# A change to a kernel

A Trainium2 kernel in Tile. Each change is traced through the code before it is run; then its result is given, and at the end why.

## The inputs

From the reference program:

~~~python
kernel_name = 'mk_gnn_ffn_d1_gnn_r16_7a6314'
~~~

The reference program's inputs, by name, type and shape:

~~~text
x: float32 [3125, 256]
src: int32 [103125]
dst: int32 [103125]
L0_gnn_W1: float32 [256, 256]
L0_gnn_b1: float32 [256]
L0_gnn_W2: float32 [256, 256]
L0_gnn_b2: float32 [256]
L0_gnn_prelu_a: float32 []
L0_ffn_gate_w: float32 [256, 8]
L0_ffn_gate_b: float32 [8]
L0_ffn_W1: float32 [8, 256, 512]
L0_ffn_b1: float32 [8, 512]
L0_ffn_W2: float32 [8, 512, 256]
L0_ffn_b2: float32 [8, 256]
~~~

## The kernel

This version passes the check below. Parts that the changes do not touch are left out, as marked.

~~~python
from contextlib import ExitStack
import concourse.bass as bass
import concourse.tile as tile
from concourse import mybir
from concourse.masks import make_identity
from concourse._compat import with_exitstack
F32 = mybir.dt.float32
FR = mybir.dt.float32r
BF = mybir.dt.bfloat16
I32 = mybir.dt.int32
AF = mybir.ActivationFunctionType
ALU = mybir.AluOpType
AX = mybir.AxisListType
PSUM = bass.MemoryType.PSUM
DRAM = bass.MemoryType.DRAM
P = 128
EPS = 1e-5
N = 3125
D = 256
NT = 25
NR = N - 24 * P
NE = 103125
WIN = 6446
CR = 101
# ... lines 25 to 32 stand in the diff
    ctx: ExitStack,
    tc: tile.TileContext,
    x: bass.AP,
    src: bass.AP,
    dst: bass.AP,
    gnn_W1: bass.AP,
    gnn_b1: bass.AP,
    gnn_W2: bass.AP,
    gnn_b2: bass.AP,
    prelu_a: bass.AP,
    gate_w: bass.AP,
    gate_b: bass.AP,
    ffn_W1: bass.AP,
    ffn_b1: bass.AP,
    ffn_W2: bass.AP,
    ffn_b2: bass.AP,
    out: bass.AP,
):
    nc = tc.nc
    N, D = x.shape
    NE = src.shape[0]
    E, _, H = ffn_W1.shape
    KD = D // P
    KH = H // P
    NT = -(-N // P)
    NP = NT * P
    NF = N // P
    REM = N - NF * P
    G = 8
    NG = -(-NE // (P * G))
    C = NG * G
    S = G * P
    EF = NE // C
    ER = NE - EF * C
    BIG = float(2 * S)
    PAD_KEY = NP * NP
    assert (NP + 1) * NP < 1 << 24 and 2 * S + 1 < NP and 0 < ER and EF == P - 1
    const = ctx.enter_context(tc.tile_pool(name="const", bufs=1))
    keep = ctx.enter_context(tc.tile_pool(name="keep", bufs=1))
    dram = ctx.enter_context(tc.tile_pool(name="dram", bufs=1, space=bass.MemoryType.DRAM))
    A = dram.tile([(NP + 1) * NP, 1], F32, name="A")
    A_rows = A.rearrange("(r c) o -> r (c o)", c=NP)
    def rows_of(t):
        return min(P, N - t * P)
    def bcast(ap, n):
        return bass.AP(tensor=ap.tensor, offset=ap.offset, ap=[[0, P], [1, n]])
    ident = const.tile([P, P], F32, name="ident")
    make_identity(nc, ident)
    eps = const.tile([P, 1], F32, name="eps")
    nc.vector.memset(eps, EPS)
    lnx = keep.tile([P, NT, D], F32, name="lnx")
    xw = keep.tile([P, NT, D + 1], F32, name="xw")
    acc = keep.tile([P, NT, D + 1], F32, name="acc")
    inv_h = keep.tile([P, NT], F32, name="inv_h")
    inv_n = keep.tile([P, NT], F32, name="inv_n")
    scat = ExitStack()
    sp = scat.enter_context(tc.tile_pool(name="sp", bufs=1))
    sw = scat.enter_context(tc.tile_pool(name="sw", bufs=3))
    xp = scat.enter_context(tc.tile_pool(name="xp", bufs=3))
    ps_row = scat.enter_context(tc.tile_pool(name="ps_row", bufs=2, space=bass.MemoryType.PSUM))
    ps_a = scat.enter_context(tc.tile_pool(name="ps_a", bufs=2, space=bass.MemoryType.PSUM))
    src_i = sp.tile([P, C], I32, name="src_i")
    dst_i = sp.tile([P, C], I32, name="dst_i")
    nc.vector.memset(src_i, 0)
    nc.vector.memset(dst_i, NP)
    for t_i, e in ((src_i, src), (dst_i, dst)):
        nc.sync.dma_start(t_i[0:EF, :], e[0 : EF * C].rearrange("(p c) -> p c", c=C))
        nc.sync.dma_start(t_i[EF:P, 0:ER], e[EF * C : NE].rearrange("(o c) -> o c", o=1))
    zero = sp.tile([P, NP], F32, name="zero")
    nc.gpsimd.memset(zero, 0.0)
    for t in range(NT):
        eng = nc.sync if t % 2 else nc.scalar
        eng.dma_start(A_rows[t * P : (t + 1) * P, :], zero)
    nc.sync.dma_start(A_rows[NP : NP + 1, :], zero[0:1, :])
    wT = []
    for i, W in enumerate((gnn_W1, gnn_W2)):
        w = sp.tile([P, KD, D], F32, name=f"gw{i}")
        nc.scalar.dma_start(w, W.rearrange("(c p) i -> p c i", p=P))
        pw = ps_a.tile([P, KD, D], F32, name="pw", tag="pa")
        for c in range(KD):
# ... lines 113 to 115 left out
        nc.scalar.copy(wt, pw)
        wT.append(wt)
    gb = []
    for i, b in enumerate((gnn_b1, gnn_b2)):
        t = const.tile([P, D], F32, name=f"gb{i}")
        nc.scalar.dma_start(t, bcast(b, D))
        gb.append(t)
# ... lines 123 to 136 left out
    nc.gpsimd.iota(spare_i, pattern=[[0, NG], [1, G]], base=PAD_KEY + 1, channel_multiplier=G)
# ... lines 138 to 143 left out
    nc.gpsimd.iota(m_i, pattern=[[1, LW]], base=-(S - P), channel_multiplier=-1)
# ... lines 145 to 161 left out
    def project(t, h, wt, work, psum):
# ... lines 163 to 166 left out
        nc.scalar.copy(hT, pt)
# ... lines 168 to 170 left out
        nc.scalar.copy(xw[:, t, 0:D], px)
    def load_rows(eng, o, t):
# ... lines 173 to 175 left out
        eng.dma_start(o[0:r, :], x[t * P : t * P + r, :])
# ... lines 177 to 182 left out
    def keys_row(g):
        pr = ps_row.tile([P, G, P], F32, name="pr")
        for c in range(G):
            nc.tensor.transpose(
                pr[:, c, :], key[:, g * G + c : g * G + c + 1].to_broadcast([P, P]), ident
            )
        return pr.rearrange("p c q -> p (c q)")
    before = []
    for g in range(NG):
# ... lines 192 to 207 left out
        for c in range(G):
# ... lines 209 to 223 left out
            now.append(d)
        before = now
    scat.close()
    last_scatters = before
    ffw = ctx.enter_context(tc.tile_pool(name="ffw", bufs=1))
    W1 = ffw.tile([P, E, KD, H], F32, name="W1")
    W2 = ffw.tile([P, E, KH, D], F32, name="W2")
# ... lines 231 to 236 left out
    ) as ps_p:
        TG = 4
        groups = [list(range(a, min(a + TG, NT))) for a in range(0, NT, TG)]
        def conv(layer):
            wd = D + 1 if layer == 0 else D
            for h in range(NT):
# ... lines 243 to 251 left out
                def turned(g):
# ... lines 253 to 255 left out
                    at = atp.tile([P, TG, P], F32, name="at")
                    nc.scalar.copy(at[:, : len(g), :], pt[:, : len(g), :])
# ... lines 258 to 286 left out
        for e in range(E):
            nc.scalar.dma_start(W1[:, e], ffn_W1[e].rearrange("(k p) h -> p k h", p=P))
            nc.scalar.dma_start(W2[:, e], ffn_W2[e].rearrange("(k p) d -> p k d", p=P))
# ... lines 290 to 298 left out
    wk = ctx.enter_context(tc.tile_pool(name="wk", bufs=3))
    blk = ctx.enter_context(tc.tile_pool(name="blk", bufs=2))
    ps_s = ctx.enter_context(tc.tile_pool(name="ps_s", bufs=2, space=bass.MemoryType.PSUM))
# ... lines 302 to 304 left out
    nc.gpsimd.iota(tri_i, pattern=[[-1, E], [1, E]], base=0, channel_multiplier=0)
# ... lines 306 to 308 left out
    def prepare(ts):
# ... lines 310 to 312 left out
        for j, t in enumerate(ts):
# ... lines 314 to 323 left out
            xf = wk.tile([P, D], F32, name="xf")
            layernorm(xf, acc[:, t, :D], wk)
            pt = ps_s.tile([P, KD, P], F32, name="pt2", tag="pss")
            for k in range(KD):
                nc.tensor.transpose(pt[:, k, :], xf[:, k * P : (k + 1) * P], ident)
            nc.scalar.copy(xfT[:, :, j, :], pt)
# ... lines 330 to 335 left out
        nc.vector.tensor_reduce(red[:, :n], lg, AX.X, ALU.max)
        nc.vector.tensor_tensor(lg, lg, red[:, :n, None].to_broadcast([P, n, E]), op=ALU.subtract)
        nc.scalar.activation(lg, lg, AF.Exp)
        nc.vector.tensor_reduce(red[:, :n], lg, AX.X, ALU.add)
        nc.vector.reciprocal(red[:, :n], red[:, :n])
        nc.vector.tensor_tensor(lg, lg, red[:, :n, None].to_broadcast([P, n, E]), op=ALU.mult)
        rank = blk.tile([P, TB, E], F32, name="rank")
        for j in range(n):
            p_f = logits[:, j, None, :].to_broadcast([P, E, E])
            p_e = logits[:, j, :, None].to_broadcast([P, E, E])
# ... lines 346 to 351 left out
            nc.vector.tensor_reduce(rank[:, j, :], gt, AX.X, ALU.add)
        cw = blk.tile([P, TB, E], F32, name="cw")
        nc.vector.scalar_tensor_tensor(cw[:, :n, :], rank[:, :n, :], 2.0, lg, op0=ALU.is_lt, op1=ALU.mult)
        for j, t in enumerate(ts):
            pc = ps_s.tile([E, P], F32, name="pc", tag="pss")
            nc.tensor.transpose(pc, cw[:, j, :], ident)
            cwT = wk.tile([E, P], F32, name="cwT")
            nc.scalar.copy(cwT, pc)
# ... lines 360 to 363 left out
    def experts(ts, xfT, cw):
        n = len(ts)
        w = n * P
        for e in range(E):
# ... lines 368 to 377 left out
            for j, t in enumerate(ts):
                py = ps_y.tile([P, D], F32, name="py")
                for f in range(KH):
                    nc.tensor.matmul(
                        py, hT[:, f, j * P : (j + 1) * P], W2[:, e, f, :],
# ... lines 383 to 402 left out
def _main(ctx, tc, nc, a, out, seen):
    def pool(name, bufs, side="left", **kw):
        return tc.tile_pool(name=name, bufs=bufs, side=side, **kw)
    def apart(now, before, why):
        for o in before:
            tc.declare_no_dep(now.ins, o.ins, reason=why)
        before.append(now)
# ... lines 410 to 413 left out
    AT = dram.tile([NT * P, NT * P], BF, name="AT")
    dn = dram.tile([NT * P], F32, name="dn")
    lnd = dram.tile([N, D], F32, name="lnd")
    LROWS = 7 * NT * P + SLOTS * P
# ... lines 418 to 436 left out
    nc.vector.tensor_copy(xH[:, :, D : D + 2], one[:, None, :].to_broadcast([P, NT, 2]))
    iw = s1.enter_context(pool("iw", 1))
    identb = iw.tile([P, P], BF, name="identb")
# ... lines 440 to 456 left out
    nc.gpsimd.iota(h0r, pattern=[[2, P]], base=0, channel_multiplier=0, allow_small_or_imprecise_dtypes=True)
    h0s = first.tile([CR, P], F32, name="h0s")
    nc.gpsimd.iota(h0s, pattern=[[1, P]], base=0, channel_multiplier=0, allow_small_or_imprecise_dtypes=True)
    off = first.tile([CR, 13], F32, name="off")
    nc.gpsimd.iota(off, pattern=[[-256, 13]], base=0, channel_multiplier=0, allow_small_or_imprecise_dtypes=True)
    h0 = iw.tile([P, 13, 2], F32, name="h0")
    nc.gpsimd.iota(h0, pattern=[[256, 13], [1, 2]], base=0, channel_multiplier=2,
                   allow_small_or_imprecise_dtypes=True)
    nc.gpsimd.iota(h0[:, 12, :], pattern=[[1, 2]], base=3072, channel_multiplier=1,
# ... lines 466 to 469 left out
    R = {}
    def find(b0, b1):
# ... lines 472 to 478 left out
        nc.vector.tensor_tensor(lt, pf[:, :, 0:64], h0[:, b0:b1, 0:1].to_broadcast([P, nb, 64]), op=ALU.is_lt)
        nc.vector.tensor_reduce(cnt[:, b0:b1], lt, AX.X, ALU.add)
# ... lines 481 to 484 left out
    def fetch(b):
        k, ng, base = batch_of(b)
# ... lines 487 to 498 left out
    def norm_a(c):
        xt = first.tile([P, 5, D], F32, name="xt", bufs=2)
        xts[c] = xt
        if c < 20:
            eng = nc.scalar if c % 10 else nc.sync
            eng.dma_start(xt, a["x"][c * P : (c + 5) * P].rearrange("(t p) d -> p t d", p=P))
# ... lines 505 to 515 left out
    def norm_b(c):
# ... lines 517 to 522 left out
        for t in range(c, c + 5):
# ... lines 524 to 531 left out
            nc.scalar.copy(xH[0:r, t, 0:D], ln[0:r])
# ... lines 533 to 537 left out
    iol = iw.tile([P, P], BF, name="iol")
    nc.gpsimd.iota(iol, pattern=[[1, P]], base=0, channel_multiplier=0, allow_small_or_imprecise_dtypes=True)
    ioc = iw.tile([P, 50], BF, name="ioc")
    nc.gpsimd.iota(ioc, pattern=[[1, 50]], base=0, channel_multiplier=0, allow_small_or_imprecise_dtypes=True)
# ... lines 542 to 545 left out
    def keys(b):
        k, ng, base = batch_of(b)
        src = R[b][0:ng, 0, :]
        dst = R[b][0:ng, 1, :]
        sq = wk.tile([P, P], F32, name="sq")
        nc.scalar.activation(sq[0:ng], dst, AF.Square, scale=8.0, bias=qb[0:ng, b : b + 1])
        nb = wk.tile([P, P], I32, name="nb")
        nc.vector.tensor_scalar(nb[0:ng], src, 1.0 / 128, -63.5 / 128, op0=ALU.mult, op1=ALU.add)
        kk = wk.tile([P, 2, P], BF, name="kk")
        nc.vector.scalar_tensor_tensor(kk[0:ng, 0], nb[0:ng], -128.0, src, op0=ALU.mult, op1=ALU.add)
        nc.vector.scalar_tensor_tensor(kk[0:ng, 1], nb[0:ng], 2.0, sq[0:ng], op0=ALU.mult, op1=ALU.add)
        pk = ps_k.tile([P, 2, P], BF, name="pkk", tag="pk")
        for j in range(2):
            nc.tensor.transpose(pk[:, j, 0:ng], kk[0:ng, j, :], identb[0:ng, 0:ng])
        k2 = wk.tile([P, 2, P, 2], BF, name="k2")
        nc.scalar.copy(k2[:, :, 0:ng, :], pk[:, :, 0:ng, None].to_broadcast([P, 2, ng, 2]))
        return k2
    def build(b, k2, step):
        k, ng, base = batch_of(b)
        ab = afp.tile([P, NT, 2, P], FR, name="ab")
        if k == 1:
            nc.vector.tensor_copy(ab[:, :, 0, :], one[:, 1:2, None].to_broadcast([P, NT, P]))
        for g0 in range(0, ng, G):
            n = min(G, ng - g0)
            ohl = ohp.tile([P, G, P], BF, name="ohl")
            nc.vector.tensor_tensor(
                ohl[:, 0:n].rearrange("p g (a b) -> p g a b", b=2),
                iol.rearrange("p (a b) -> p a b", b=2)[:, None, :, :].to_broadcast([P, n, 64, 2]),
                k2[:, 0, g0 : g0 + n, None, :].to_broadcast([P, n, 64, 2]), op=ALU.is_equal,
            )
            ohc = ohp.tile([P, G, 50], BF, name="ohc")
            nc.vector.tensor_tensor(
                ohc[:, 0:n].rearrange("p g (a b) -> p g a b", b=2),
                ioc.rearrange("p (a b) -> p a b", b=2)[:, None, :, :].to_broadcast([P, n, 25, 2]),
                k2[:, 1, g0 : g0 + n, None, :].to_broadcast([P, n, 25, 2]), op=ALU.is_equal,
# ... lines 581 to 586 left out
            if k == 2:
                q0 = g0 % 64
                av = ab[:, :, g0 // 64, :].rearrange("p n (k g) -> p n k g", k=2)[:, :, :, q0 : q0 + n]
                nc.scalar.copy(av.rearrange("p n k (h g) -> p n k h g", g=8), pv)
            else:
                for h in range((n + 7) // 8):
                    m = min(8, n - 8 * h)
                    nc.scalar.copy(ab[:, :, 0, g0 + 8 * h : g0 + 8 * h + m], pv[:, :, 0, h, 0:m])
# ... lines 595 to 613 left out
    def split_ef(t, m, pe, work):
        bi = binv[0:m, t : t + 1]
        if pe.shape[1] > D:
            nc.scalar.copy(deg_e[0:m, t : t + 1], pe[0:m, D : D + 1])
# ... lines 618 to 638 left out
    for b in range(13):
        def step(i, ab):
# ... lines 641 to 653 left out
            if i == 3:
                mms.append(gather1(2 * b, ab))
            if i == 7:
                mms.append(gather1(2 * b + 1, ab))
# ... lines 658 to 663 left out
    def spread(c0, w, g):
        ab = abp.tile([P, 2560], BF, name="ab2").rearrange("p (t n) -> p t n", t=5)
        nc.sync.dma_start_transpose(ab[:, :, 0:w], AT[c0 : c0 + w, g * 640 : g * 640 + 640])
        ar = arp.tile([P, 2560], FR, name="ar2").rearrange("p (t n) -> p t n", t=5)
        for q in range(5):
            nc.scalar.copy(ar[:, q, 0:w], ab[:, q, 0:w])
# ... lines 670 to 682 left out
    for i in range(2):
# ... lines 684 to 686 left out
        nc.scalar.copy(wt[:, 0], wf)
        nc.vector.tensor_tensor(wt[:, 1], wf, wt[:, 0], op=ALU.subtract)
        wT.append(wt)
# ... lines 690 to 698 left out
    nc.vector.tensor_copy(ones, one[:, 0:1].to_broadcast([P, P]))
# ... lines 700 to 702 left out
    nc.gpsimd.iota(fill[:, :, 1], pattern=[[1, LROWS // P]], base=0, channel_multiplier=LROWS // P)
# ... lines 704 to 709 left out
    def to_nodes(c, steps):
        c0, w = CH[c]
        acc = [ps_a.tile([P, 512], F32, name=f"acc{k}") for k in range(2)]
        pd = ps_p.tile([P, 512], F32, name="pd", tag="pp")
        for g in range(5):
            ab, ar = ready.pop(g) if c == 0 and g in ready else spread(c0, w, g)
            dp = wk2.tile([P, 512], FR, name="dp")
            with nc.allow_low_precision(reason="integers up to 640"):
                nc.vector.tensor_reduce(dp[:, 0:w], ab[:, :, 0:w].rearrange("p t n -> p n t"), AX.X, ALU.add)
# ... lines 719 to 733 left out
        for k in range(2):
            gf = wk2.tile([P, 512], F32, name="gf")
            nc.vector.tensor_tensor(gf[:, 0:w], acc[k][:, 0:w], drow[:, 0:w], op=ALU.mult)
            nc.scalar.copy(gh[:, k, 0, 0:w], gf[:, 0:w])
            nc.vector.tensor_tensor(gh[:, k, 1, 0:w], gf[:, 0:w], gh[:, k, 0, 0:w], op=ALU.subtract)
        return gh
    def project(c, gh):
        c0, w = CH[c]
        hh = wk2.tile([P, 2, 2, 512], FR, name="hh", bufs=1)
        def one_half(o):
            def go():
                ph = ps_p.tile([P, 512], F32, name="ph", tag="pp")
# ... lines 746 to 756 left out
                nc.scalar.copy(hh[:, o, 0, 0:w], r1[:, 0:w])
                nc.vector.tensor_tensor(hh[:, o, 1, 0:w], r1[:, 0:w], hh[:, o, 0, 0:w], op=ALU.subtract)
            return go
        def second():
            for s0 in range(0, w, P):
                n = (c0 + s0) // P
                px = ps_p.tile([P, D], F32, name="px", tag="pp")
# ... lines 764 to 768 left out
                nc.scalar.copy(xw2[:, n, 0:D], px)
                nc.vector.tensor_tensor(xw2[:, n, D + 2 :], px, xw2[:, n, 0:D], op=ALU.subtract)
        return [one_half(0), one_half(1), lambda: None, second]
    steps = []
    for c in range(len(CH)):
        gh = to_nodes(c, steps)
        for f in steps:
            f()
        steps = project(c, gh)
    for f in steps:
        f()
    s2b.close()
    nc.sync.dma_start(dinv, dn.rearrange("(n p) -> p n", p=P))
    for b in range(13):
        k = 2 if b < 12 else 1
        c0, w = 256 * b, 128 * k
        acc = [ps_a.tile([P, 512], F32, name=f"acc{q}") for q in range(k)]
        for n0 in (0, 10, 20):
            nn = min(10, NT - n0)
            ab = abp.tile([P, 2560], BF, name="ab2").rearrange("p (n c) -> p n c", n=10)
            nc.sync.dma_start(
                ab[:, 0:nn, 0:w], AT[n0 * P : (n0 + nn) * P, c0 : c0 + w].rearrange("(n p) c -> p n c", p=P)
            )
            ar = arp.tile([P, 2560], FR, name="ar2").rearrange("p (n c) -> p n c", n=10)
            for n in range(0, nn, 5):
                nc.scalar.copy(ar[:, n : n + 5, 0:w], ab[:, n : n + 5, 0:w])
            for q in range(k):
                m = P if k == 2 else NR
                for n in range(nn):
                    for j in range(2):
                        v = slice(0, D) if j == 0 else slice(D + 2, W)
                        nc.tensor.matmul(acc[q][0:m, 0:D], ar[:, n, q * P : q * P + m], xw2[:, n0 + n, v],
                                         start=(n0 + n + j == 0), stop=(n0 + n == NT - 1 and j == 1))
        for q in range(k):
            split_ef(2 * b + q, P if k == 2 else NR, acc[q][:, 0:D], None)
    xbp.close()
    w1_pool = ctx.enter_context(pool("w1", 1, reuse_waits="tile"))
    W1 = w1_pool.tile([P, E, 2, 2, H], FR, name="W1")
    b1c8 = w1_pool.tile([P, E, H], F32, name="b1c8")
    xg_pool = ctx.enter_context(pool("xg", 1, reuse_waits="tile"))
    gp = ExitStack()
    gc = gp.enter_context(pool("gc", 1, reuse_waits="tile"))
    gw = gp.enter_context(pool("gw", 1, reuse_waits="tile"))
    gx = ExitStack()
    gn = gx.enter_context(pool("gn", 1, reuse_waits="tile"))
    sp2.close()
    abx.close()
    abp = s2.enter_context(pool("abp2", 2, "right", reuse_waits="tile"))
    sp3 = ExitStack()
    ps_q = sp3.enter_context(pool("ps_q", 2, "right", space=PSUM, reuse_waits="tile"))
    sp4 = ExitStack()
    ps_a = sp4.enter_context(pool("ps_a2", 2, space=PSUM, reuse_waits="tile"))
    identf = const.tile([P, P], F32, name="identf")
    make_identity(nc, identf)
    b2c = gc.tile([P, D], F32, name="b2c")
    nc.scalar.dma_start(b2c, bcast(a["gnn_b2"], D))
    gatew = gc.tile([P, 2, E], F32, name="gatew")
    nc.scalar.dma_start(gatew, a["gate_w"].rearrange("(k p) e -> p k e", p=P))
    gateb = gc.tile([P, E], F32, name="gateb")
    nc.scalar.dma_start(gateb, bcast(a["gate_b"], E))
    oma = gc.tile([P, 1], F32, name="oma")
    nc.vector.tensor_scalar(oma, nslope, 1.0, None, op0=ALU.add)
    tri = gc.tile([P, E, E], BF, name="tri")
    nc.gpsimd.iota(tri, pattern=[[1, E], [-1, E]], base=0, channel_multiplier=0,
                   allow_small_or_imprecise_dtypes=True)
    nc.vector.tensor_scalar(tri, tri, 0.0, None, op0=ALU.is_gt)
    trib = gc.tile([P, P], BF, name="trib")
    nc.gpsimd.iota(trib, pattern=[[1, P]], base=0, channel_multiplier=-1, allow_small_or_imprecise_dtypes=True)
    nc.vector.tensor_scalar(trib, trib, 0.0, None, op0=ALU.is_gt)
    oneb = gc.tile([P, P], BF, name="oneb")
    nc.vector.memset(oneb, 1.0)
    ebase = gc.tile([P, E], F32, name="ebase")
    nc.gpsimd.iota(ebase, pattern=[[NT * P, E]], base=0, channel_multiplier=0, allow_small_or_imprecise_dtypes=True)
    kc = gc.tile([P, 2, E], F32, name="kc")
    nc.gpsimd.iota(kc, pattern=[[1, 2], [0, E]], base=0, channel_multiplier=0,
                   allow_small_or_imprecise_dtypes=True)
    ent = gc.tile([P, NT, 2, 4], I32, name="ent")
    for i, t0, n in ((0, 24, 1), (1, 0, 24)):
        for j in range(2):
            nc.gpsimd.iota(ent[:, i : i + n, :, j], pattern=[[P, n], [0, 2]], base=t0 * P, channel_multiplier=1)
    nc.vector.memset(ent[:, :, :, 2:4], 0)
# ... lines 850 to 857 stand in the diff
    lo = gc.tile([1, E, E], F32, name="lo")
    nc.vector.tensor_scalar(lo, tri[0:1].rearrange("p e f -> p f e"), -1.0, 1.0, op0=ALU.mult, op1=ALU.add)
    sl_f = gc.tile([1, SLOTS, 1], F32, name="sl_f")
    nc.gpsimd.iota(sl_f, pattern=[[1, SLOTS], [0, 1]], base=0, channel_multiplier=0,
                   allow_small_or_imprecise_dtypes=True)
    used = gc.tile([1, 1, E], F32, name="used")
    tabs = const.tile([1, 2, SLOTS], I32, name="tabs")
    def load_w(dst, raw, es, eng):
# ... lines 866 to 874 stand in the diff
    def rows_of(ap, b):
        k, t, r = span(b)
        return ap[t * P : t * P + k * P if k == 2 else N].rearrange("(q p) d -> p q d", q=k)
    F = {}
    def before(b):
        k, t, r = span(b)
        xt = gn.tile([P, 2, D], F32, name="xt2", bufs=2)
        nc.sync.dma_start(xt[0:r, 0:k], rows_of(a["x"], b))
        lb = gn.tile([P, 2, D], F32, name="lb", bufs=2)
        nc.sync.dma_start(lb[0:r, 0:k], rows_of(lnd, b))
        nc.gpsimd.tensor_tensor(lb[0:r, 0:k], lb[0:r, 0:k], b2c[0:r, None].to_broadcast([r, k, D]), op=ALU.add)
        F[b] = [xt, lb]
    def finish1(b, accs):
        k, t, r = span(b)
        u = F[b][1][0:r, 0:k]
# ... lines 890 to 896 stand in the diff
        k, t, r = span(b)
        xt, lb, xf = F[b]
        u, x2 = lb[0:r, 0:k], xt[0:r, 0:k]
        nc.vector.scalar_tensor_tensor(u, xf[0:r, 0:k], oma[0:r], u, op0=ALU.mult, op1=ALU.add)
        nc.vector.tensor_tensor(x2, u, x2, op=ALU.add)
        nc.sync.dma_start(rows_of(acc_d[0:N], b), x2)
        st2 = gn.tile([P, 2, 6], F32, name="st2", bufs=2)
        mv2 = gn.tile([P, 2, 2], F32, name="mv2", bufs=2)
        for q in range(k):
            nc.vector.bn_stats(st2[0:r, q], x2[:, q])
        for q in range(k):
            nc.vector.bn_aggr(mv2[0:r, q], st2[0:r, q])
        rs2 = gn.tile([P, 2], F32, name="rs2", bufs=2)
        nc.scalar.activation(rs2[0:r, 0:k], mv2[0:r, 0:k, 1], AF.Sqrt, bias=eps[0:r], scale=1.0)
        F[b] += [mv2, rs2]
    def finish3(b):
        k, t, r = span(b)
        xt, lb, xf, mv2, rs2 = F[b]
        nc.vector.reciprocal(rs2[0:r, 0:k], rs2[0:r, 0:k])
        for q in range(k):
            nc.vector.tensor_scalar(xf[0:r, q], xt[0:r, q], mv2[0:r, q, 0:1], rs2[0:r, q : q + 1],
                                    op0=ALU.subtract, op1=ALU.mult)
        nc.sync.dma_start(rows_of(lnd, b), xf[0:r, 0:k])
    def finish4(b):
        k, t, r = span(b)
        xf = F[b][2]
        pt = ps_q.tile([P, 2, 2, P], F32, name="pt", tag="pp")
        for q in range(k):
            for j in range(2):
                nc.tensor.transpose(pt[:, q, j, 0:r], xf[0:r, q, j * P : j * P + P], identf[0:r, 0:r])
        xfT = gn.tile([P, 2, 2, P], F32, name="xfT")
        nc.scalar.copy(xfT[:, 0:k, :, 0:r], pt[:, 0:k, :, 0:r])
        F[b] = xfT
    def finish5(b):
        k, t, r = span(b)
        i = (t + 1) % NT
        xfT = F.pop(b)
        pg = ps_q.tile([P, 2, E], F32, name="pg", tag="pp")
        for q in range(k):
            for j in range(2):
                nc.tensor.matmul(pg[0:r, q], xfT[:, q, j, 0:r], gatew[:, j], start=(j == 0), stop=(j == 1))
        nc.vector.tensor_tensor(lgA[0:r, i : i + k], pg[0:r, 0:k], gateb[0:r, None].to_broadcast([r, k, E]), op=ALU.add)
    listed = []
    def gate1(i, k):
        lg = lgA[:, i : i + k]
        red = gw.tile([P, 8], F32, name="red")[:, 0:k]
        nc.vector.tensor_reduce(red, lg, AX.X, ALU.max)
        nc.vector.tensor_tensor(lg, lg, red[:, :, None].to_broadcast([P, k, E]), op=ALU.subtract)
        nc.scalar.activation(lg, lg, AF.Exp)
    def gate2(i, k):
        lg = lgA[:, i : i + k]
        red = gw.tile([P, 8], F32, name="red")[:, 0:k]
        nc.vector.tensor_reduce(red, lg, AX.X, ALU.add)
        nc.vector.reciprocal(red, red)
        nc.vector.tensor_tensor(lg, lg, red[:, :, None].to_broadcast([P, k, E]), op=ALU.mult)
    def gate3(i, k):
        lg = lgA[:, i : i + k]
        pf = lg[:, :, None, :].to_broadcast([P, k, E, E])
        pe = lg[:, :, :, None].to_broadcast([P, k, E, E])
        eq = gw.tile([P, 8, E, E], BF, name="eq")[:, 0:k]
        nc.vector.tensor_tensor(eq, pf, pe, op=ALU.is_equal)
        gt = gw.tile([P, 8, E, E], BF, name="gt")[:, 0:k]
        nc.vector.tensor_tensor(gt, pf, pe, op=ALU.is_gt)
        nc.vector.tensor_tensor(eq, eq, tri[:, None].to_broadcast([P, k, E, E]), op=ALU.mult)
        nc.vector.tensor_tensor(gt, gt, eq, op=ALU.add)
        rank = gw.tile([P, 8, E], F32, name="rank")[:, 0:k]
        nc.vector.tensor_reduce(rank, gt, AX.X, ALU.add)
# ... lines 964 to 975 stand in the diff
        nc.vector.tensor_tensor(mk, rank[:, :, None, :].to_broadcast([P, k, 2, E]),
                                kc[:, None].to_broadcast([P, k, 2, E]), op=ALU.is_equal)
        pos = gw.tile([P, 8, E], F32, name="pos")[:, 0:k]
        nc.vector.tensor_tensor(pos, pp, ebase[:, None].to_broadcast([P, k, E]), op=ALU.add)
        wm = gw.tile([P, 8, 2, E], F32, name="wm")[:, 0:k]
        nc.vector.tensor_tensor(wm, mk, lg[:, :, None, :].to_broadcast([P, k, 2, E]), op=ALU.mult)
        nc.vector.tensor_tensor(mk, mk, pos[:, :, None, :].to_broadcast([P, k, 2, E]), op=ALU.mult)
        nc.vector.tensor_reduce(ent.bitcast(F32)[:, i : i + k, :, 2], wm, AX.X, ALU.add)
        dst = gw.tile([P, 8, 2], F32, name="dst")[:, 0:k]
        nc.vector.tensor_reduce(dst, mk, AX.X, ALU.add)
        dsti = gw.tile([P, 8, 2], I32, name="dsti", bufs=2)[:, 0:k]
        nc.vector.tensor_scalar(dsti, dst, float(LROWS - 1), None, op0=ALU.min)
        for q in range(k):
            r = NR if i + q == 0 else P
            for j in range(2):
                d = nc.gpsimd.indirect_dma_start(
                    out=lst, out_offset=bass.IndirectOffsetOnAxis(ap=dsti[0:r, q, j : j + 1], axis=0),
                    in_=ent[0:r, i + q, j, :], in_offset=None,
                )
                apart(d, listed, "distinct rows of the list")
    def count(name, pc):
        f = gw.tile([1, 1, E], F32, name=name)
        fi = gw.tile([1, E], I32, name=name + "i")
        nc.vector.tensor_scalar(fi, pc, 1.0 / P, (-63.5 if name == "full" else 63.5) / P, op0=ALU.mult, op1=ALU.add)
        nc.vector.tensor_copy(f[:, 0], fi)
        return f
    def places(f, s0, s1, step, first_row):
        le = gw.tile([1, E, E], F32, name="le")
        nc.vector.tensor_tensor(le, lo, f.to_broadcast([1, E, E]), op=ALU.mult)
        cend = gw.tile([1, 1, E], F32, name="cend")
        nc.vector.tensor_reduce(cend[:, 0, :], le, AX.X, ALU.add)
        S7, n = E - 1, s1 - s0
        past = gw.tile([1, SLOTS, S7], BF, name="past")[:, 0:n]
        nc.vector.tensor_tensor(past, sl_f[:, 0:n].to_broadcast([1, n, S7]), cend[:, :, 0:S7].to_broadcast([1, n, S7]),
                                op=ALU.is_ge)
        se = gw.tile([1, 2, SLOTS], F32, name="se")[:, :, 0:n]
        nc.vector.tensor_reduce(se[:, 0], past, AX.X, ALU.add)
        nc.vector.tensor_tensor(past, past, step[:, :, 0:S7].to_broadcast([1, n, S7]), op=ALU.mult)
        nc.vector.tensor_reduce(se[:, 1], past, AX.X, ALU.add)
# ... lines 1015 to 1023 stand in the diff
        cend = places(full, 0, EARLY, step, 0.0)
        nc.vector.tensor_tensor(used, full, cend, op=ALU.subtract)
        nc.vector.tensor_scalar(used, used, float(EARLY), 0.0, op0=ALU.add, op1=ALU.max)
# ... lines 1027 to 1034 stand in the diff
        nc.vector.tensor_scalar(step, f, -1.0, float(NT), op0=ALU.mult, op1=ALU.add)
        nc.vector.tensor_tensor(step, step, used, op=ALU.subtract)
        nc.vector.tensor_tensor(step[:, :, 0 : E - 1], step[:, :, 0 : E - 1], used[:, :, 1:], op=ALU.add)
        places(f, EARLY, SLOTS, step, used[:, 0, 0:1])
    def fetch_rows(s):
# ... lines 1040 to 1046 stand in the diff
        rows[s] = (le_, xg)
    rows, xTs, hbs, hTs, evs = {}, {}, {}, {}, {}
    parts = [(b, t0) for b in [12] + list(range(12)) for t0 in (0, 10, 20)]
    abs_, ars = {}, {}
    def load(c):
        b, t0 = parts[c]
        tt = min(10, NT - t0)
        w = P * span(b)[0]
        ab = abp.tile([P, 2560], BF, name="ab2")[:, 0 : 10 * w].rearrange("p (n c) -> p n c", n=10)
        nc.sync.dma_start_transpose(ab[:, 0:tt, :], AT[256 * b : 256 * b + w, t0 * P : (t0 + tt) * P])
        abs_[c] = ab
    def convert(c):
        b, t0 = parts[c]
        tt = min(10, NT - t0)
        w = P * span(b)[0]
        ab = abs_.pop(c)
        ar = arp.tile([P, 2560], FR, name="ar2").rearrange("p (n c) -> p n c", n=10)
        h = (tt + 1) // 2
        nc.scalar.copy(ar[:, 0:h, 0:w], ab[:, 0:h, :])
        nc.vector.tensor_copy(ar[:, h:tt, 0:w], ab[:, h:tt, :])
        ars[c] = ar
    def products(c, acc):
        b, t0 = parts[c]
        ar = ars.pop(c)
        for q in range(span(b)[0]):
            for n in range(min(10, NT - t0)):
                t = t0 + n
                m = P if t < 24 else NR
                for j in range(2):
                    nc.tensor.matmul(acc[q][:, 0:D], ar[0:m, n, q * P : q * P + P], efH[0:m, t, j],
                                     start=(t + j == 0), stop=(t == NT - 1 and j == 1))
    ET = mybir.EngineType
    sched = ExitStack()
    sched.enter_context(tc.manual_schedule(engines={ET.PE, ET.DVE, ET.SP, ET.Activation}))
    for c in range(2):
        load(c)
    convert(0)
    load(2)
    convert(1)
    accs = {}
    order = [12] + list(range(12))
    for c, (b, t0) in enumerate(parts):
        u, j = divmod(c, 3)
        p1 = order[u - 1] if u >= 1 else None
        p2 = order[u - 2] if u >= 2 else None
        if j == 0:
            accs[b] = [ps_a.tile([P, 512], F32, name=f"acc{q}") for q in range(span(b)[0])]
            before(b)
        if c + 3 < len(parts):
            load(c + 3)
        if c + 2 < len(parts):
            convert(c + 2)
        products(c, accs[b])
        if j == 0:
            if p2 is not None:
                finish4(p2)
            if p1 is not None:
                finish1(p1, accs.pop(p1))
            if u < 8:
                load_w(W1, a["ffn_W1"], slice(u, u + 1), nc.scalar)
            if u == 8:
                nc.scalar.dma_start(b1c8, bcast(a["ffn_b1"], E * H).rearrange("p (e h) -> p e h", e=E))
        if j == 1:
            if p1 is not None:
                finish2(p1)
            if p2 is not None:
                finish5(p2)
        if j == 2:
            if p1 is not None:
# ... lines 1116 to 1135 stand in the diff
    efp.close()
    fp = ExitStack()
    fc = fp.enter_context(pool("fc", 1, "right", reuse_waits="tile"))
    fw = fp.enter_context(pool("fw", 2, "right", reuse_waits="tile"))
    ps_h = fp.enter_context(pool("ps_h", 2, space=PSUM, reuse_waits="tile"))
    ps_t = fp.enter_context(pool("ps_t", 2, space=PSUM, reuse_waits="tile"))
    W2 = fc.tile([P, E, 2, 4, D], FR, name="W2")
    for e in range(E):
        load_w(W2, a["ffn_W2"], slice(e, e + 1), nc.sync)
    b2c8 = fc.tile([P, E, D], F32, name="b2c8")
    nc.sync.dma_start(b2c8, bcast(a["ffn_b2"], E * D).rearrange("p (e h) -> p e h", e=E))
    def turn_x(s):
        xg = rows[s][1]
        pt = ps_t.tile([P, 4, P], F32, name="pt4")
        for j in range(2):
            nc.tensor.transpose(pt[:, j], xg[:, j * P : j * P + P], identf)
        xT = fw.tile([P, 2, 2, P], FR, name="xT")
        nc.scalar.copy(xT[:, 0], pt[:, 0:2])
        nc.vector.tensor_tensor(xT[:, 1], pt[:, 0:2], xT[:, 0], op=ALU.subtract)
        xTs[s] = xT
    def hidden(s, hb):
        ep = nc.tensor.value_load(tabs[0:1, 0, s : s + 1], min_val=0, max_val=E - 1)
        ev = nc.vector.value_load(tabs[0:1, 0, s : s + 1], min_val=0, max_val=E - 1)
        xT = xTs.pop(s)
        ph = ps_h.tile([P, H], F32, name="ph")
        i = 0
        for k in range(2):
            for wj, xj in ((0, 0), (0, 1), (1, 0)):
                nc.tensor.matmul(ph, xT[:, xj, k], W1[:, bass.ds(ep, 1), wj, k].rearrange("p a b -> p (a b)"),
                                 start=(i == 0), stop=(i == 5))
                i += 1
        nc.vector.tensor_tensor(hb, ph, b1c8[:, bass.ds(ev, 1)].rearrange("p a b -> p (a b)"), op=ALU.add)
        hbs[s] = hb
        evs[s] = ep, ev
    def gelu(s):
        nc.scalar.activation(hbs[s], hbs[s], AF.Gelu)
    def turn_h(s):
        hb = hbs.pop(s)
        pt = ps_t.tile([P, 4, P], F32, name="pt4")
        for j in range(4):
            nc.tensor.transpose(pt[:, j], hb[:, j * P : j * P + P], identf)
        hT = fl.tile([P, 2, 4, P], FR, name="hT")
        nc.scalar.copy(hT[:, 0], pt)
        nc.vector.tensor_tensor(hT[:, 1], pt, hT[:, 0], op=ALU.subtract)
        hTs[s] = hT
    def result(s):
        le_, hT = rows.pop(s)[0], hTs.pop(s)
        ep, ev = evs.pop(s)
        py = ps_y.tile([P, D], F32, name="py")
        i = 0
        for k in range(4):
            for wj, xj in ((0, 0), (0, 1), (1, 0)):
                nc.tensor.matmul(py, hT[:, xj, k], W2[:, bass.ds(ep, 1), wj, k].rearrange("p a b -> p (a b)"),
                                 start=(i == 0), stop=(i == 11))
                i += 1
        yo = fl.tile([P, D], F32, name="yo")
        nc.vector.tensor_tensor(yo, py, b2c8[:, bass.ds(ev, 1)].rearrange("p a b -> p (a b)"), op=ALU.add)
        nc.scalar.activation(yo, yo, AF.Copy, scale=le_.bitcast(F32)[:, 2:3])
        nc.gpsimd.indirect_dma_start(
            out=acc_d, out_offset=bass.IndirectOffsetOnAxis(ap=le_[:, 1:2], axis=0), in_=yo, in_offset=None,
            compute_op=ALU.add,
        )
    def early(s):
# ... lines 1199 to 1248 stand in the diff
            turn_h(i)
        if h < SLOTS:
            gelu(h)
        if 0 < i:
            result(i - 1)
        if i == 0:
            gate2(17, 8)
        if i == 1:
            rank = gate3(17, 8)
        if i == 3:
            gate4(17, 8, rank)
        if i == 4:
            places_late()
            dsum = const.tile([P, 1], F32, name="dsum")
            nc.vector.tensor_reduce(dsum, deg_e, AX.X, ALU.add)
            pn = ps_q.tile([1, 1], F32, name="pn", tag="pp")
            nc.tensor.matmul(pn, dsum, one[:, 0:1], start=True, stop=True)
            nc.vector.tensor_copy(seen, pn)
    sched.close()
    fp.close()
    gp.close()
    sp3.close()
    half = 12 * P
    for j, eng in ((0, nc.sync), (1, nc.scalar)):
        rows_ = slice(j * half, (j + 1) * half)
        eng.dma_start(out[rows_].rearrange("(s r) d -> s (r d)", s=16), acc_d[rows_].rearrange("(s r) d -> s (r d)", s=16))
    nc.sync.dma_start(out[24 * P : N], acc_d[24 * P : N])
def layout(I):
    import numpy as np
    src = np.concatenate([np.asarray(I["src"], np.int32), np.zeros(16 * WIN + 112 - NE, np.int32)])
    dst = np.concatenate([np.asarray(I["dst"], np.int32), np.full(16 * WIN + 112 - NE, 4095, np.int32)])
    sw = np.lib.stride_tricks.sliding_window_view
    win = np.concatenate([sw(src, 128)[::16], sw(dst, 128)[::16]], 1)
    fine = np.concatenate([dst[15 : 16 * WIN : 16], np.full(CR * 64 - WIN, 4095, np.int32)]).reshape(CR, 64)
    prev = np.concatenate([np.zeros((1, 64), np.int32), fine[:-1]])
    last = np.concatenate([np.full(1, -1, np.int32), fine[:-1, 63]])[:, None]
    nz = (np.arange(CR) > 0).astype(np.int32)[:, None]
    tab = np.concatenate([fine, prev, last, nz], 1)
    T = lambda w: np.ascontiguousarray(np.asarray(w).T)
    w = {}
    for k, n in (("ffn_W1", H), ("ffn_W2", D)):
        w[k] = np.ascontiguousarray(np.asarray(I["L0_" + k]).reshape(E, -1, P, n).transpose(2, 0, 1, 3))
    return {"wT0": T(I["L0_gnn_W1"]), "wT1": T(I["L0_gnn_W2"]), "win": np.ascontiguousarray(win),
            "tab": np.ascontiguousarray(tab), **w}
_RAW = [
    "x", "src", "dst", "L0_gnn_W1", "L0_gnn_b1", "L0_gnn_W2", "L0_gnn_b2", "L0_gnn_prelu_a",
    "L0_ffn_gate_w", "L0_ffn_gate_b", "L0_ffn_W1", "L0_ffn_b1", "L0_ffn_W2", "L0_ffn_b2",
]
def program(tc, raw, lay, out):
    lay = dict(lay, x=raw["x"])
    for k in ("gnn_b1", "gnn_b2", "ffn_b1", "ffn_b2"):
        lay[k] = raw["L0_" + k]
    lay.update(prelu_a=raw["L0_gnn_prelu_a"], gate_w=raw["L0_ffn_gate_w"], gate_b=raw["L0_ffn_gate_b"])
    with tc.tile_pool(name="seen", bufs=1) as sp:
        seen = sp.tile([1, 1], I32, name="seen")
        main(tc, lay, out, seen)
        n = tc.nc.values_load(seen[0:1, 0:1], min_val=0, max_val=NE)
    with tc.If(n != NE):
        general(tc, *[raw[k] for k in _RAW], out)
def kernel(**inputs):
    import numpy as _np
    import concourse.bacc as _bacc
    import concourse.tile as _tile
    from concourse import mybir as _mybir
    from concourse.bass_utils import run_bass_kernel_spmd as _run
    nc = _bacc.Bacc("TRN2", target_bir_lowering=False, num_devices=1)
    arrays = {}
    def take(name, a):
        a = _np.ascontiguousarray(a)
        if a.ndim == 0:
            a = a.reshape(1)
        arrays[f"in_{name}_dram"] = a
        return nc.dram_tensor(f"in_{name}_dram", a.shape, _mybir.dt.from_np(a.dtype), kind="ExternalInput").ap()
    raw = {k: take(k, inputs[k]) for k in _RAW}
    lay = {k: take("lay_" + k, a) for k, a in layout(inputs).items()}
    o = nc.dram_tensor(
        "out_0_dram", inputs["x"].shape, _mybir.dt.from_np(_np.dtype("float32")), kind="ExternalOutput"
    ).ap()
    with _tile.TileContext(nc) as tc:
        program(tc, raw, lay, o)
    r = _run(nc, [arrays], core_ids=[0])
    return r.results[0]["out_0_dram"]
~~~

## The check

Each version is built for the chip and then run in the instruction-level simulator with its race detector on. The run must end, and the outputs must be finite and agree with the reference within bounds. A version can fail by a data race, a semaphore race, a deadlock, NaN or inf, wrong values, a read of memory that it has not written, or a refusal by the build. The simulator fills memory that was never written with NaN and refuses most reads of bytes that still belong to an earlier tile. Tile gives a tile its slot at its first write; tiles of one tag take their slots in the order in which the code first writes them, while other ready work may be reordered; a deadlock over slots is found when the kernel is built.

## Change 1, to the kernel above

~~~diff
--- before.py
+++ after.py
@@ -25,8 +25,9 @@
 G = 16
 E = 8
 H = 512
-EARLY = 12
+EARLY = 16
 HB = 8
+XB = 6
 SLOTS = 56
 @with_exitstack
 def general(
@@ -850,8 +851,8 @@
     lgA = gc.tile([P, NT, E], F32, name="lgA")
     nc.vector.memset(lgA[:, 0], 0.0)
     mbA = gc.tile([P, NT, E], BF, name="mbA")
-    pmA = gc.tile([P, NT, E], BF, name="pmA")
-    nc.vector.memset(pmA[:, 0], 0.0)
+    base = [gc.tile([P, 1, E], BF, name="base0")]
+    nc.vector.memset(base[0], 0.0)
     valid = gc.tile([P, 1], F32, name="valid")
     nc.gpsimd.iota(valid, pattern=[[0, 1]], base=0, channel_multiplier=1, allow_small_or_imprecise_dtypes=True)
     nc.vector.tensor_scalar(valid, valid, float(NR), None, op0=ALU.is_lt)
@@ -866,9 +867,12 @@
         eng.dma_start(
             dst.bitcast(F32)[:, es, 1], raw[:, es]
         )
-    def split_w(dst, e, eng):
+    def split_h(dst, e):
+        nc.scalar.copy(dst[:, e, 0], dst.bitcast(F32)[:, e, 1])
+    def split_w(dst, e, eng, late=False):
         raw = dst.bitcast(F32)[:, e, 1]
-        nc.scalar.copy(dst[:, e, 0], raw)
+        if eng is not nc.vector or not late:
+            nc.scalar.copy(dst[:, e, 0], raw)
         eng.tensor_tensor(dst[:, e, 1], raw, dst[:, e, 0], op=ALU.subtract)
     def span(b):
         return (2, 2 * b, P) if b < 12 else (1, 24, NR)
@@ -890,7 +894,7 @@
         for q in range(k):
             nc.vector.scalar_tensor_tensor(u[:, q], accs[q][0:r, 0:D], dinv[0:r, t + q : t + q + 1], u[:, q],
                                            op0=ALU.mult, op1=ALU.add)
-        xf = gn.tile([P, 2, D], F32, name="xf")
+        xf = gn.tile([P, 2, D], F32, name="xf", bufs=2)
         nc.scalar.activation(xf[0:r, 0:k], u, AF.Relu, scale=-1.0)
         F[b].append(xf)
     def finish2(b):
@@ -964,12 +968,16 @@
         nc.vector.tensor_scalar(mbA[:, i : i + k], rank, 2.0, None, op0=ALU.is_lt)
         if i == 0:
             nc.vector.tensor_scalar(mbA[:, 0], mbA[:, 0], valid, None, op0=ALU.mult)
-        for q in range(i, min(i + k, NT - 1)):
-            nc.vector.tensor_tensor(pmA[:, q + 1], pmA[:, q], mbA[:, q], op=ALU.add)
+        new = gw.tile([P, 1, E], F32, name="new")
+        nc.vector.tensor_reduce(new[:, 0], mbA[:, i : i + k].rearrange("p q e -> p e q"), AX.X, ALU.add)
+        base.append(gc.tile([P, 1, E], BF, name=f"base{len(base)}"))
+        nc.vector.tensor_tensor(base[-1], base[-2], new, op=ALU.add)
         return rank
     def gate4(i, k, rank):
         pp = ps_q.tile([P, 8, E], F32, name="pp", tag="pp")[:, 0:k]
-        nc.tensor.matmul(pp, oneb, pmA[:, i : i + k], start=True, stop=False)
+        nc.tensor.matmul(pp, oneb, base[-2].to_broadcast([P, k, E]), start=True, stop=False)
+        for q in range(1, k):
+            nc.tensor.matmul(pp[:, q:], oneb, mbA[:, i : i + k - q], start=False, stop=False)
         nc.tensor.matmul(pp, trib, mbA[:, i : i + k], start=False, stop=True)
         lg = lgA[:, i : i + k]
         mk = gw.tile([P, 8, 2, E], F32, name="mk")[:, 0:k]
@@ -1015,9 +1023,9 @@
         nc.vector.scalar_tensor_tensor(se[:, 1], se[:, 1], first_row, sl_f[:, 0:n, 0], op0=ALU.add, op1=ALU.add)
         nc.vector.tensor_copy(tabs[:, :, s0:s1], se)
         return cend
-    def places_early(i):
+    def places_early():
         pc = ps_q.tile([1, E], F32, name="pc", tag="pp")
-        nc.tensor.matmul(pc, oneb[:, 0:1], pmA[:, i], start=True, stop=True)
+        nc.tensor.matmul(pc, oneb[:, 0:1], base[-1][:, 0], start=True, stop=True)
         full = count("full", pc)
         step = gw.tile([1, 1, E], F32, name="step")
         nc.vector.tensor_scalar(step, full, -1.0, float(NT), op0=ALU.mult, op1=ALU.add)
@@ -1027,8 +1035,7 @@
         nc.vector.tensor_tensor(used, used, full, op=ALU.min)
     def places_late():
         pc = ps_q.tile([1, E], F32, name="pc", tag="pp")
-        nc.tensor.matmul(pc, oneb[:, 0:1], pmA[:, NT - 1], start=True, stop=False)
-        nc.tensor.matmul(pc, oneb[:, 0:1], mbA[:, NT - 1], start=False, stop=True)
+        nc.tensor.matmul(pc, oneb[:, 0:1], base[-1][:, 0], start=True, stop=True)
         f = count("rest", pc)
         nc.vector.tensor_tensor(f, f, used, op=ALU.subtract)
         step = gw.tile([1, 1, E], F32, name="step")
@@ -1040,7 +1047,7 @@
         row = nc.sync.value_load(tabs[0:1, 1, s : s + 1], min_val=0, max_val=LROWS // P - 1)
         le_ = xg_pool.tile([P, 4], I32, name="le_", bufs=EARLY + 8)
         nc.sync.dma_start(le_, lst.rearrange("(j p) c -> j p c", p=P)[bass.ds(row, 1)].rearrange("j p c -> p (j c)"))
-        xg = xg_pool.tile([P, D], F32, name="xg", bufs=8)
+        xg = xg_pool.tile([P, D], F32, name="xg", bufs=XB)
         nc.gpsimd.indirect_dma_start(
             out=xg, out_offset=None, in_=lnd, in_offset=bass.IndirectOffsetOnAxis(ap=le_[:, 0:1], axis=0)
         )
@@ -1116,20 +1123,19 @@
                 finish3(p1)
             if 1 <= u < 9:
                 split_w(W1, u - 1, nc.gpsimd)
-        for i, k, v in ((0, 5, 4), (5, 6, 7), (11, 6, 10)):
+        for i, k, v in ((0, 7, 5), (7, 6, 8), (13, 4, 10)):
             if (u, j) == (v, 2):
                 gate1(i, k)
             if (u, j) == (v + 1, 0):
                 gate2(i, k)
-            if (u, j) == (v + 1, 1):
+            if (u, j) == (v + 1, 2):
                 rank = gate3(i, k)
+                if i == 7:
+                    places_early()
             if (u, j) == (v + 2, 0):
                 gate4(i, k, rank)
-        if (u, j) == (9, 1):
-            places_early(11)
-        for s in {(10, 2): (0, 1, 2), (11, 0): (3, 4, 5), (11, 1): (6, 7)}.get((u, j), ()):
+        for s in {(11, 1): (0, 1, 2), (11, 2): (3, 4, 5)}.get((u, j), ()):
             fetch_rows(s)
-    finish4(10)
     finish1(11, accs.pop(11))
     sp4.close()
     s2.close()
@@ -1199,50 +1205,58 @@
         hidden(s, fw.tile([P, H], F32, name="hb", bufs=HB))
         if s + 2 < HB + 1:
             turn_x(s + 2)
-        if 1 <= s < 5:
-            fetch_rows(s + 7)
+        if s + XB < EARLY:
+            fetch_rows(s + XB)
     turn_x(0)
     turn_x(1)
     early(0)
+    finish4(10)
     early(1)
     finish2(11)
+    early(2)
     finish5(10)
-    early(2)
     finish3(11)
+    split_h(W2, 0)
     early(3)
-    split_w(W2, 0, nc.vector)
     finish4(11)
+    split_w(W2, 0, nc.vector, True)
+    split_h(W2, 1)
     early(4)
-    split_w(W2, 1, nc.vector)
-    split_w(W2, 2, nc.gpsimd)
     finish5(11)
     gate1(17, 8)
+    split_w(W2, 1, nc.vector, True)
+    split_w(W2, 2, nc.gpsimd)
     early(5)
-    split_w(W2, 3, nc.vector)
     for s in range(5):
         gelu(s)
+    split_h(W2, 3)
     early(6)
     gelu(5)
-    split_w(W2, 4, nc.vector)
+    split_w(W2, 3, nc.vector, True)
+    split_h(W2, 4)
     split_w(W2, 5, nc.gpsimd)
     gelu(6)
     early(7)
     gelu(7)
-    split_w(W2, 6, nc.vector)
-    split_w(W2, 7, nc.vector)
+    split_w(W2, 4, nc.vector, True)
+    split_h(W2, 6)
+    split_w(W2, 7, nc.gpsimd)
+    split_w(W2, 6, nc.vector, True)
     gx.close()
     fl = fp.enter_context(pool("fl", 2, reuse_waits="tile"))
     ps_y = fp.enter_context(pool("ps_y", 2, space=PSUM, reuse_waits="tile"))
     sched.close()
     sched.enter_context(tc.manual_schedule(engines={ET.PE, ET.DVE, ET.SP}))
     for i in range(0, SLOTS + 1):
+        if HB + XB <= i + HB + XB < EARLY:
+            fetch_rows(i + HB + XB)
         if EARLY <= i + 5 < SLOTS:
             fetch_rows(i + 5)
-        if i < 3:
-            turn_x(i + 9)
+        if HB + 1 <= i + HB + 1 < EARLY:
+            turn_x(i + HB + 1)
         if EARLY <= i + 2 < SLOTS:
             turn_x(i + 2)
-        h = i + 8 if i < 4 else i + 1 if i + 1 >= EARLY else SLOTS
+        h = i + HB if i + HB < EARLY else i + 1 if i + 1 >= EARLY else SLOTS
         if h < SLOTS:
             hidden(h, fw.tile([P, H], F32, name="hb", bufs=HB))
         if i < SLOTS:
~~~

### Trace

1. Hunks in order.
- Constants: `EARLY` 12 to 16, new `XB = 6`.
- `pmA` removed; list `base` of [P,1,E] bf16 tiles in `gc`, `base0` zeroed.
- `split_h` added; `split_w` gains `late`.
- Tag `xf` in `gn` gets two slots.
- `gate3` makes `new` (gw) and the next `base`; `gate4` builds its prefix in PSUM tile `pp`.
- `places_early` and `places_late` read `base[-1]`.
- Tag `xg` drops from 8 slots to `XB`; `le_` grows with `EARLY`.
- Gate groups become (0,7), (7,6), (13,4), still followed by (17,8); the fetch schedule moves; `finish4(10)` moves after `early(0)`.
- The W2 splits are re-spread, and the final loop is indexed by `HB`, `XB`, `EARLY`.

2. Is each gate group complete when gated? `finish5(p2)` runs at (u,1) with p2 = order[u-2] and fills i = (t+1) % 25. At u=5 it has covered batches 12, 0, 1, 2, so i=0..6, and `gate1(0,7)` is at (5,2). At u=8 batch 5 gives i up to 12, and group (7,6) starts at (8,2). At u=10 batch 7 gives i=16, and (13,4) starts at (10,2); its `gate4` falls at (12,0), which exists since u reaches 12. Batches 8 to 11 fill i=17..24, with `finish5(11)` printed before `gate1(17,8)`. The groups tile 0..24.

3. Does `base[-2]` name the right prefix at `gate4`? `gate3` calls land at (6,2), (9,2), (11,2) and loop i=1; `gate4` at (7,0), (10,0), (12,0) and i=3. No second append falls between a pair. At `gate4(0,7)` the list is base0, base1, so `base[-2]` is zero. At `gate4(17,8)` it is base3, the sum over i<17.

4. Is the prefix arithmetic right? For k=4, the first matmul covers `pp` with `start=True`. Then q=1 adds `mbA[:, i : i + 3]` to `pp[:, 1:]`, q=2 adds two columns to `pp[:, 2:]`, q=3 one. Column 3 receives blocks i+2, i+1, i: the exclusive prefix. `trib` adds the rows within a block. The shapes agree at every trip.

As to written bits, the Trainium skill's PSUM page says a matmul without the first flag accumulates where the bit is set. The opening matmul sets every column used, and the later ones address subsets within one bank. All operands are bf16 in SBUF, and per-partition counts of at most 25 are exact in bf16. The reduction goes to F32 `new`, so no low-precision reduction is added.

5. Can the early slots run ahead of filled rows? `places_early()` follows `gate3(7,6)` and uses base2, counts over i<13. There are (12*128 + 53)*2 = 3178 pairs. With eight remainders of at most 127, the number of full tiles is at least (3178-1016)/128 = 16.89, hence 17, covering EARLY=16. The old figures were 2666 pairs, at least 13 tiles, against 12. All rows of a full tile come from i<13, scattered by `gate4(7,6)` at (10,0), and the first fetch is at (11,1). Their `lnd` rows were stored by `finish3` earlier. `places_late` reads base4 at i=4, after its append at i=1.

6. Does `finish4(10)` lose its input? `finish1(11)` now takes an `xf` before batch 10 is transposed. With two slots, 11 takes the slot of 9, whose `finish4(9)` ran at (12,0). `finish4(10)` reads `F[10][2]`, intact. `xfT` follows the order finish4(10), finish5(10), finish4(11), finish5(11), so one slot suffices. `ps_q` and `gn` are still open: `gx.close()` and `sp3.close()` come later.

7. Does six-slot `xg` lock? The loop fetches 0..5. `early(0)` turns 2 and fetches 6 into slot 0, already turned by `turn_x(0)`. `early(7)` fetches 13 into the slot of 7, turned in `early(5)`. Loop i=0 fetches 14 over 8, turned in `early(6)`; i=1 fetches 15 over 9, turned at i=0. Turns 9..15 occur at i=0..6. Fetch 16 comes at i=11, over 10. In the steady state fetch i+5 and turn i+2 keep at most four waiting. `le_` has 24 slots: fetch 24 at i=19 replaces 0, used last by `result(0)` at i=1.

8. Are hidden slots covered once each? i=0..7 gives h=8..15; i=8..14 gives none; i=15 gives 16; after that i+1. Tile hb 8 goes into hb 0's slot while `turn_h(0)` is printed later. Does that close a cycle? The DVE add of `hidden(8)` waits for PE transposes of `turn_h(0)`. PE only passes the `hidden(8)` matmuls into `ph`, whose slot was freed by the add of `hidden(6)`. The transposes need gelu(0), done before, and a `pt4` slot freed by turn_x(8). No wait returns to the hb 8 add. At i=7, hb 15 against `turn_h(7)` is the same shape: `pt4` then needs the release of `turn_h(6)`, whose DVE subtract precedes that add. At i=15 hb 16 takes the slot of hb 8, turned at i=8.

xT has two slots: `turn_x(9)` takes that of 7, consumed in `early(7)`; `turn_x(10)` that of 8, consumed at i=0; `turn_x(18)` at i=16 that of 16, consumed at i=15.

Registers: at i=1 entries 0..9 live before `result(0)`. The span between `hidden(i+8)` and `result(i-1)` holds at ten through i=7, the peak reached at i=1 to 3 before.

9. Is every W2 high half written before its subtract? Experts 0, 1, 3, 4, 6 each have `split_h` printed ahead of `split_w(..., nc.vector, True)`. Experts 2, 5, 7 go through gpsimd, where `eng is not nc.vector` keeps the copy. Were the identity test to fail, the copy would merely repeat before the subtract. Only SBUF is touched by GpSimd. All eight occur once.

10. DRAM order: `finish3(11)` stores `lnd` on SP after fetches up to 8. Gather 8 needs slot 2, freed by `turn_x(2)` in `early(0)`, so that store's wait ends. Fetch 9 follows the store and is not needed until `turn_x(9)` at loop i=0. Scatters of `gate4(13,4)` precede fetch 6 in the code, and Tile orders both through `lst`.

11. Space: `xg` loses 2048 bytes per partition, `xf` gains 2048. `pmA` gives back 400, against five 16-byte `base` tiles, `new` of 32 bytes and four `le_` of 16. No growth worth a sum, even if small tiles pad to 32.

12. Weighing: no fault was found. The riskiest new access is `xg` with six slots under the longer early run; `if s + XB < EARLY:` after `turn_x(s + 2)` closes it, together with the loop order in step 7. The early count is closed by the bound of 17 full tiles against 16. Some uncertainty stays with lines left out. The forecast is a pass.

Verdict before the run: it passes the check (chance of passing: 84 in 100).

### Result

The version passed the check.

## Why change 1 passed

A near version deadlocked:

~~~text
DeadlockException: Deadlock detected!
Tile xf_9726 (needed by I-9727, InstActivation from kernel.py::898) is waiting for a slot of tag 'xf' (without tag= or offset=, a tile's tag is its name) of pool 'gn' (bufs=1); all of that tag's slots are held by xf_9599.
If the tiles on a line above must be live at the same time, raise bufs= for their tag or give some of them another tag.
  line 1341, in kernel: with _tile.TileContext(nc) as tc:
~~~

From that version to this one:

~~~diff
--- before.py
+++ after.py
@@ -895,5 +895,5 @@
             nc.vector.scalar_tensor_tensor(u[:, q], accs[q][0:r, 0:D], dinv[0:r, t + q : t + q + 1], u[:, q],
                                            op0=ALU.mult, op1=ALU.add)
-        xf = gn.tile([P, 2, D], F32, name="xf")
+        xf = gn.tile([P, 2, D], F32, name="xf", bufs=2)
         nc.scalar.activation(xf[0:r, 0:k], u, AF.Relu, scale=-1.0)
         F[b].append(xf)
~~~

The tightest place is tag `xf`. The change moves `finish4(10)` from before `finish1(11)` to after `early(0)`. Batch 10's `xf` is still waiting to be transposed when `nc.scalar.activation(xf[0:r, 0:k], u, AF.Relu, scale=-1.0)` writes batch 11's. `xf = gn.tile([P, 2, D], F32, name="xf", bufs=2)` lets 11 take the slot of batch 9, whose `finish4` ran at (u,j) = (12,0).

With one slot the message reports I-9727, an InstActivation, waiting for xf_9726 while xf_9599 holds the slot. These are likely batches 11 and 10, since the message gives no batch.

The cycle follows from the code. PE and Activation are both listed in `tc.manual_schedule`, so each keeps its written order. Activation stands at that Relu, ahead of `nc.scalar.copy(xT[:, 0], pt[:, 0:2])` of `turn_x(0)`. PE needs that copy for the matmuls of `hidden(0)` in `early(0)`, and `finish4(10)`, which would free the slot, comes after them on PE.

The original kernel had one slot and was protected by `finish4(10)` standing before `finish1(11)`. The deciding rule, that a tile waits until a slot of its tag is free, is stated in the message.

On a chip. No chip run of this version is shown, and a pass in the simulator leaves that open.

The trace in hindsight. The forecast was right. Step 6 decided it: two `xf` slots, with 11 taking that of 9. It asked only about lost input, and did not follow the cycle that one slot would make. Step 12 ranked `xg` as the riskiest place; the near run shows that `xf` was a real one.

Step 8 is false in "`pt4` then needs the release of `turn_h(6)`". The last uses of that two-slot tag are `turn_x(15)`, `turn_h(6)`, `turn_h(7)`, so `turn_h(7)` takes the slot of `turn_x(15)`. Its subtract also precedes the add of `hidden(15)`, so the conclusion stands.

The pass settles the slot doubts over `xg`, `hb` and `pt4` for the build.

To carry over. When a tile's last reader is moved behind a later write of the same tag under a manual schedule, follow each engine's written order from the waiting write to the reader that frees the slot. If that path returns to the waiting write, give the tag another slot or put that reader back before the write.
